# A change to a kernel

A Trainium2 kernel in raw Bass. Each change is traced through the code before it is run; then its result is given, and at the end why.

## The inputs

From the reference program:

~~~python
kernel_name = 'mk_adaln_d1_jaxref_r8_9651f8'
~~~

The reference program's inputs, by name, type and shape:

~~~text
L0_attn_x: float32 [16, 256, 128]
L0_attn_Wq: float32 [128, 128]
L0_attn_bq: float32 [128]
L0_attn_Wk: float32 [128, 128]
L0_attn_bk: float32 [128]
L0_attn_Wv: float32 [128, 128]
L0_attn_bv: float32 [128]
L0_attn_Wo: float32 [128, 128]
L0_attn_bo: float32 [128]
L0_attn_W1: float32 [128, 512]
L0_attn_b1: float32 [512]
L0_attn_W2: float32 [512, 128]
L0_attn_b2: float32 [128]
L0_attn_g1: float32 [128]
L0_attn_beta1: float32 [128]
L0_attn_g2: float32 [128]
L0_attn_beta2: float32 [128]
L0_ffn_W_r: float32 [128, 128]
L0_ffn_W_k: float32 [128, 128]
L0_ffn_W_v: float32 [128, 128]
L0_ffn_mu_r: float32 [128]
L0_ffn_mu_k: float32 [128]
L0_c: float32 [16, 128]
L0_wmod: float32 [128, 768]
~~~

## The kernel

This version passes the check below. Parts that the changes do not touch are left out, as marked.

~~~python
from contextlib import ExitStack
import numpy as np
import concourse.bass as bass
from concourse import mybir
F32 = mybir.dt.float32
BF16 = mybir.dt.bfloat16
ALU = mybir.AluOpType
ACT = mybir.ActivationFunctionType
S, L, D = 16, 256, 128
NC = L // 128
H, DH = 16, 8
FF = 4
# ... lines 13 to 19 stand in the diff
    with ExitStack() as ctx:
        def sb(name, shape, dt=F32):
            return ctx.enter_context(nc.sbuf_tensor(name, shape, dt))
        def sem(name):
            return ctx.enter_context(nc.semaphore(name))
        banks = [ctx.enter_context(nc.psum_tensor(f"bank{i}", [128, 512], F32)) for i in range(8)]
        wq, wk, wv, wo = (sb(n, [128, D]) for n in ("wq", "wk", "wv", "wo"))
        w1 = sb("w1", [128, FF * 128])
        w2 = sb("w2", [128, FF, D])
        wmod = sb("wmod", [128, 6 * D])
        mix_w = sb("mix_w", [128, 3, D])
        mix_wT = sb("mix_wT", [128, 3 * D])
# ... lines 32 to 46 stand in the diff
        gate_sign = sb("gate_sign", [S, 2, D])
        gate_pos = sb("gate_pos", [S, 2, D])
        gate_size = sb("gate_size", [S, 2, D])
        gates = sb("gates", [S, 2, D])
        mod_rows = sb("mod_rows", [S, 4, D])
# ... lines 52 to 60 left out
        x_all = sb("x_all", [128, S * NC, D])
        bv_row = [sb(f"bv_row{p}", [128, D]) for p in range(2)]
        gm_rows = [sb(f"gm_rows{p}", [128, 3, D]) for p in range(2)]
        n1 = [sb(f"n1_{p}", [128, NC, D]) for p in range(2)]
        hT = [sb(f"hT{p}", [128, L]) for p in range(2)]
        exp_k = sb("exp_k", [128, NC, D])
        k_sb = sb("k_sb", [128, NC, D])
        exp_q = sb("exp_q", [128, L])
        qT = sb("qT", [128, L])
        a_sb = sb("a_sb", [128, D + 1])
        wv_mod = sb("wv_mod", [128, D])
        ksum = a_sb[:, D:D + 1]
        kv_raw = sb("kv_raw", [128, D])
        kvs = sb("kvs", [128, D + H])
        den = sb("den", [128, NC, H])
        rden = sb("rden", [128, NC, H])
        att = sb("att", [128, NC, D])
        attT = sb("attT", [128, L])
        ny = sb("ny", [128, NC, D])
        x1T = sb("x1T", [128, L])
        hid = sb("hid", [128, FF, L])
        z1 = sb("z1", [128, NC, D])
# ... lines 83 to 92 stand in the diff
        wv_gate = sb("wv_gate", [128, D])
# ... lines 94 to 103 stand in the diff
        row_loaded, bias_loaded, rows_stored = map(sem, ("row_loaded", "bias_loaded", "rows_stored"))
        bv_in = [sem(f"bv_in{p}") for p in range(2)]
        gm_in = [sem(f"gm_in{p}") for p in range(2)]
# ... lines 107 to 125 stand in the diff
        out_dram = out.rearrange("s (c p) d -> s p c d", p=128)
        def chunked(bank):
            return bank[:, 0:NC * D].rearrange("p (c d) -> p c d", c=NC)
        def steps(eng, step):
            for t in range(STEPS_DEEP + 1):
                step(0, t)
            with eng.Fori(STEPS_DEEP // 2, S // 2 - 1) as j:
                for off in (1, 2):
# ... lines 134 to 139 stand in the diff
            if isinstance(count, int):
                count = min(count, most)
                if count <= 0:
                    return
            eng.wait_ge(signal, count)
        block = ctx.enter_context(nc.Block())
        @block.sync
        def _(sp):
            sp.dma_start(x_all[:, 0:NC, :], x_dram[:, 0:NC, :]).then_inc(x_in[0], 16)
# ... lines 149 to 151 left out
            sp.dma_start(x_all[:, NC:2 * NC, :], x_dram[:, NC:2 * NC, :]).then_inc(x_in[1], 16)
            sp.dma_start(wv[:, :], a["Wv"]).then_inc(wvo_loaded, 16)
            sp.dma_start(wo[:, :], a["Wo"]).then_inc(wvo_loaded, 16)
            sp.dma_start(x_all[:, 2 * NC:4 * NC, :], x_dram[:, 2 * NC:4 * NC, :]).then_inc(x_in[2], 16)
# ... lines 156 to 159 left out
            sp.dma_start(x_all[:, 4 * NC:, :], x_dram[:, 4 * NC:, :]).then_inc(x_in[3], 16)
            sp.wait_ge(dve_setup, 8)
            sp.dma_start(scratch, mod_rows[:, :, :]).then_inc(rows_stored, 16)
            sp.wait_ge(rows_stored, 16)
            def load_bv(j, off):
# ... lines 165 to 167 left out
                need(sp, kvr_ok, s - 1)
                sp.dma_start(bv_row[p][:, :], scratch[bass.ds(s, 1), BV_ROW, :].broadcast_to([128, D])).then_inc(bv_in[p], 16)
            def load_gm(j, off):
# ... lines 171 to 173 left out
                need(sp, wvg_ok, s - 1)
                sp.dma_start(gm_rows[p][:, :, :],
                             scratch[bass.ds(s, 1), G_ROW:, :].broadcast_to([128, 3, D])).then_inc(gm_in[p], 16)
            def store(j, off):
# ... lines 178 to 180 left out
                need(sp, out_ok, s + 1)
                sp.dma_start(out_dram[bass.ds(s, 1), :, :, :].squeeze(0), out_sb[:, :, :]).then_inc(stored, 16)
# ... lines 183 to 188 left out
            sp.wait_ge(stored, 16 * S)
        @block.scalar
        def _(act):
# ... lines 192 to 195 left out
            for i, name in enumerate(("bk", "bq", "bo", "b2")):
                act.dma_start(bias3[:, i, :], a[name].rearrange("(a d) -> a d", a=1).broadcast_to([3, D])).then_inc(bias_loaded, 16)
            for i, name in enumerate(("g2", "beta2", "bv")):
                act.dma_start(row_in[:, i, :], a[name].rearrange("(a d) -> a d", a=1).broadcast_to([S, D])).then_inc(row_loaded, 16)
            act.wait_ge(pe_setup, 1)
            nc.scalar.activation(tanh_c[:, :], banks[0][:, 0:S], ACT.Tanh, scale=0.5).then_inc(act_setup, 1)
            act.wait_ge(pe_setup, 2)
            nc.scalar.activation(vec_cols[:, :], banks[5][:, 0:8], ACT.Copy).then_inc(act_setup, 1)
            act.wait_ge(pe_setup, 6)
            nc.scalar.activation(mix_wT[:, :], banks[7][:, 0:3 * D], ACT.Copy).then_inc(act_setup, 1)
            act.wait_ge(act_setup, 2)
            def col(i):
# ... lines 208 to 234 stand in the diff
                        if f == 2:
                            need(act, w1b_mm, sd + 1)
                        last = nc.scalar.activation(hid[:, f, :], banks[7 if f < 2 else 6][:, (f % 2) * L:(f % 2 + 1) * L],
# ... lines 238 to 256 stand in the diff
            nc.gpsimd.memset(ident[:, :], 0.0).then_inc(const_pool, 1)
            nc.gpsimd.memset(headmask[:, :, :], 1.0).then_inc(const_pool, 1)
            pool.wait_ge(const_pool, 2)
            nc.gpsimd.affine_select(out=ident[:, :], in_=ident[:, :], compare_op=ALU.not_equal, fill=1.0, base=0,
                                    pattern=[[-1, 128]], channel_multiplier=1).then_inc(const_pool, 1)
            nc.gpsimd.affine_select(out=headmask[:, :, :], in_=headmask[:, :, :], compare_op=ALU.is_ge, fill=0.0,
                                    base=0, pattern=[[-DH, H], [0, DH]], channel_multiplier=1).then_inc(const_pool, 1)
            pool.wait_ge(const_pool, 4)
# ... lines 265 to 280 stand in the diff
                    nc.gpsimd.tensor_tensor(out_sb[:, :, :], x2[off % 2][:, :, :], prod[:, :, :],
# ... lines 282 to 298 stand in the diff
                    nc.gpsimd.tensor_tensor(xb[:, :, :], x_all[:, bass.ds(NC * sd, NC), :],
# ... lines 300 to 315 stand in the diff
        def _(dve):
# ... lines 317 to 348 stand in the diff
            dve.wait_ge(const_pool, 5)
            nc.vector.tensor_scalar(bias3[:, 0:2, :], bias3[:, 0:2, :], 1.0, None, ALU.add).then_inc(parts, 1)
            dve.wait_ge(parts, 1)
            nc.vector.tensor_copy(part_hi[:, :, :], bias3[:, :, :]).then_inc(parts, 1)
            dve.wait_ge(parts, 2)
            nc.vector.tensor_tensor(rest1[:, :, :], bias3[:, :, :], part_hi[:, :, :], ALU.subtract).then_inc(parts, 1)
            dve.wait_ge(parts, 3)
            nc.vector.tensor_copy(part_mid[:, :, :], rest1[:, :, :]).then_inc(parts, 1)
            dve.wait_ge(parts, 4)
            nc.vector.tensor_tensor(rest2[:, :, :], rest1[:, :, :], part_mid[:, :, :], ALU.subtract).then_inc(parts, 1)
            dve.wait_ge(parts, 5)
            nc.vector.tensor_copy(part_lo[:, :, :], rest2[:, :, :]).then_inc(parts, 1)
            nc.vector.tensor_scalar(pick1[:, :, :], part_hi[:, :, :], ident[0:3, 0:1], None, ALU.mult).then_inc(parts, 1)
            dve.wait_ge(parts, 7)
            nc.vector.scalar_tensor_tensor(pick2[:, :, :], part_mid[:, :, :], ident[0:3, 1:2], pick1[:, :, :], ALU.mult,
                                           ALU.add).then_inc(parts, 1)
            dve.wait_ge(parts, 8)
# ... lines 366 to 373 stand in the diff
                raw = banks[2][0:S, 0:2 * D].rearrange("p (k d) -> p k d", k=2)
                nc.vector.tensor_scalar(gate_sign[:, :, :], raw, 0.0, 2.0, ALU.is_ge, ALU.mult)
                nc.vector.tensor_scalar(gate_pos[:, :, :], raw, 0.25, None, ALU.max).then_inc(dve_setup, 1)
                dve.wait_ge(dve_setup, 4)
                nc.vector.scalar_tensor_tensor(gate_size[:, :, :], raw, -1.0, gate_pos[:, :, :], ALU.mult,
                                               ALU.max).then_inc(dve_setup, 1)
                dve.wait_ge(dve_setup, 5)
                nc.vector.scalar_tensor_tensor(gates[:, :, :], gate_sign[:, :, :], -1.0, gate_size[:, :, :], ALU.add,
                                               ALU.mult).then_inc(dve_setup, 1)
                dve.wait_ge(dve_setup, 6)
                nc.vector.tensor_tensor(mod_rows[:, G_ROW, :], gates[:, 0, :], row_in[:, 0, :], ALU.mult)
                nc.vector.tensor_tensor(mod_rows[:, GB_ROW, :], gates[:, 0, :], row_in[:, 1, :], ALU.mult)
# ... lines 386 to 486 stand in the diff
            pe.wait_ge(const_pool, 5)
            pe.wait_ge(c_loaded, 16)
            nc.tensor.transpose(banks[0][:, 0:S], c_in[:, :], ident[0:S, 0:S]).then_inc(pe_setup, 1)
            pe.wait_ge(vec_loaded, 80)
            nc.tensor.transpose(banks[5][:, 0:8], vec_rows[:, :], ident[0:8, 0:8]).then_inc(pe_setup, 1)
            pe.wait_ge(dve_setup, 2)
            pe.wait_ge(wmod_loaded, 16)
            for i, chunk in enumerate((1, 4, 0, 3)):
                last = nc.tensor.matmul(banks[1][:, i * S:(i + 1) * S], wmod[:, chunk * D:(chunk + 1) * D], siluT[:, :],
                                        start=True, stop=True)
            last.then_inc(pe_setup, 1)
            for i, chunk in enumerate((2, 5)):
                last = nc.tensor.matmul(banks[2][0:S, i * D:(i + 1) * D], siluT[:, :], wmod[:, chunk * D:(chunk + 1) * D],
                                        start=True, stop=True)
# ... lines 501 to 507 stand in the diff
            last.then_inc(pe_setup, 1)
            pe.wait_ge(kq_loaded, 32)
            pe.wait_ge(w1_loaded, 16)
            pe.wait_ge(w2_loaded, 16)
            pe.wait_ge(parts, 9)
            pe.wait_ge(act_setup, 3)
            wrT, wkT = mix_wT[:, 0:D], mix_wT[:, D:2 * D]
            def transpose_in(bank, tile, signal):
                for c in range(NC):
                    last = nc.tensor.transpose(bank[:, c * 128:(c + 1) * 128], tile[:, c, :], ident[:, :])
                last.then_inc(signal, 1)
            def bias_into(bank, i):
                nc.tensor.matmul(chunked(bank), ones3[:, 0:128], bias_parts[:, i:i + 1, :].broadcast_to([3, NC, D]),
                                 start=True, stop=False)
            def residual_into(bank, tileT, c):
                return nc.tensor.matmul(bank[:, c * D:(c + 1) * D], tileT[:, c * 128:(c + 1) * 128], ident[:, :],
                                        start=False, stop=False, is_transpose=RES_TRANSPOSE)
            def feed_forward_out(f0, f1):
                for f in range(f0, f1):
                    for c in range(NC):
                        last = nc.tensor.matmul(banks[6][:, c * D:(c + 1) * D], hid[:, f, c * 128:(c + 1) * 128], w2[:, f, :],
                                                start=False, stop=(f == FF - 1 and c == NC - 1))
                return last
            def step(j, off):
                t = 2 * j + off
                sa, sb_, sd, sc, se = t, t - 1, t - 2, t - 3, t - 4
                if live(j, off):
# ... lines 535 to 552 stand in the diff
                    need(pe, wvg_ok, se + 1)
                    need(pe, kvr_ok, se + 4)
                    for c in range(NC):
                        last = nc.tensor.matmul(banks[3][:, c * D:(c + 1) * D], ksqT[:, c * 128:(c + 1) * 128], wv_gate[:, :],
                                                start=True, stop=True)
                    last.then_inc(v_mm, 1)
                if live(j, off):
                    need(pe, hT_ok, sa + 1)
                    need(pe, k_ok, sa)
                    bias_into(banks[4], 0)
                    for c in range(NC):
                        last = nc.tensor.matmul(banks[4][:, c * D:(c + 1) * D], hT[off % 2][:, c * 128:(c + 1) * 128],
                                                wk[:, :], start=False, stop=(c == NC - 1))
                    last.then_inc(k_mm, 1)
                    need(pe, q_ok, sa)
                    need(pe, tanh_ok, sa - 3)
# ... lines 569 to 577 stand in the diff
                    need(pe, reluk_ok, sd - 1)
                    for f in range(2):
                        last = nc.tensor.matmul(banks[7][:, f * L:(f + 1) * L], w1[:, f * 128:(f + 1) * 128], x1T[:, :],
                                                start=True, stop=True)
                    last.then_inc(w1a_mm, 1)
                    need(pe, z1_ok, sd)
                    for f in range(2):
# ... lines 585 to 602 stand in the diff
                        need(pe, prod_ok, se + 1)
                    else:
                        need(pe, kvr_ok, sa)
                    for c in range(NC):
                        nc.tensor.matmul(banks[3][:, 0:D], n1[off % 2][:, c, :], k_sb[:, c, :], start=(c == 0),
                                         stop=(c == NC - 1))
                    for c in range(NC):
# ... lines 610 to 615 stand in the diff
                    for c in range(NC):
                        residual_into(banks[6], x1T, c)
                    feed_forward_out(0, 2)
                if live(j, off):
                    need(pe, a_ok, sa + 1)
                    need(pe, wvm_ok, sa + 1)
                    nc.tensor.matmul(banks[3][:, 0:D], a_sb[:, 0:D], wv_mod[:, :], start=True, stop=True).then_inc(kv_mm, 1)
                if live(j, off - 2):
# ... lines 624 to 636 stand in the diff
_INS = {f"L0_attn_{n}": n for n in _NAMES}
_INS |= {f"L0_ffn_{n}": n for n in ("W_r", "W_k", "W_v", "mu_r", "mu_k")}
_INS |= {"L0_c": "c", "L0_wmod": "wmod"}
def kernel(**inputs):
# ... lines 641 to 644 left out
    for name, short in _INS.items():
        arr = np.ascontiguousarray(inputs[name])
        arrays[f"in_{name}"] = arr
        aps[short] = nc.dram_tensor(f"in_{name}", arr.shape, mybir.dt.from_np(arr.dtype), kind="ExternalInput").ap()
    out = nc.dram_tensor("out", (S, L, D), F32, kind="ExternalOutput").ap()
    scratch = nc.dram_tensor("mod_rows_dram", (S, 4, D), F32, kind="Internal").ap()
# ... lines 651 to 653 left out
~~~

## The check

Each version is built for the chip and then run in the instruction-level simulator with its race detector on. The run must end, and the outputs must be finite and agree with the reference within bounds. A version can fail by a data race, a semaphore race, a deadlock, NaN or inf, wrong values, a read of memory that it has not written, or a refusal by the build. The simulator fills memory that was never written with NaN and refuses most reads of bytes that still belong to an earlier tile. The race detector takes semaphore waits and drains, with what follows from them, as order. Queue order serves between TensorE's matmuls and transposes, except in the row-tile case below; on another engine it does not order a compute instruction's write after an earlier compute instruction's read, whatever the distance. It also counts as data races, when nothing orders them, two engines on one PSUM bank and 32-partition quadrant, reads included; two matmuls from different row tiles of one tiling mode into one bank and quadrant; and two Pool instructions in which different Q7 cores both read or both write the same 16 partitions, the cores being counted from each operand's start partition. A wait on an engine's compute instruction covers its earlier compute instructions. Most reads of SBUF or PSUM bytes last written under another tensor's name are refused, padding included.

## Change 1, to the kernel above

~~~diff
--- before.py
+++ after.py
@@ -13,7 +13,7 @@
 EPS_ATTN = 1e-6
 EPS_LN = 1e-5
 STEPS_DEEP = 4
-CA, CB, SA, SB = range(4)
+CA, CB, SA, SB, MOVE, KEEP, FIRST, KINDS = 0, 1, 2, 3, 4, 6, 8, 10
 BV_ROW, G_ROW, GB_ROW, GATE_ROW = range(4)
 ROWS = ("bq", "g1", "beta1", "b1", "mu_r", "mu_k")
 def build(nc, a, out, scratch):
@@ -32,15 +32,15 @@
         ident = sb("ident", [128, 128])
         ones = sb("ones", [128, 1])
         headmask = sb("headmask", [128, H, DH])
-        power = sb("power", [128, NC])
-        eps = sb("eps", [128, NC])
+        power = sb("power", [128, 3 * NC])
+        eps = sb("eps", [128, 3 * NC])
         ones3 = sb("ones3", [3, L], BF16)
         neg1 = sb("neg1", [128, 1])
         c_in = sb("c_in", [S, D])
         tanh_c = sb("tanh_c", [128, S])
         silu2 = sb("silu2", [128, S])
         siluT = sb("siluT", [128, S])
-        modT = sb("modT", [128, 4 * S])
+        modT = sb("modT", [128, KINDS, S])
         vec_rows = sb("vec_rows", [8, 128])
         vec_cols = sb("vec_cols", [128, 8])
         row_in = sb("row_in", [S, 3, D])
@@ -83,10 +83,8 @@
         xb = sb("xb", [128, NC, D])
         x2 = [sb(f"x2_{p}", [128, NC, D]) for p in range(2)]
         n3 = sb("n3", [128, NC, D])
-        h2T = sb("h2T", [128, 1 + L])
-        diff = sb("diff", [128, L])
-        xrT = sb("xrT", [128, L])
-        xkT = sb("xkT", [128, L])
+        keepT = sb("keepT", [128, 2, L])
+        mixT = sb("mixT", [128, 2, L])
         tanh_r = sb("tanh_r", [128, NC, D])
         relu_k = sb("relu_k", [128, L])
         ksqT = sb("ksqT", [128, L])
@@ -94,10 +92,11 @@
         prod = sb("prod", [128, NC, D])
         out_sb = sb("out_sb", [128, NC, D])
         NORMS = ("n1", "ny", "z", "n3")
-        stats = {n: sb(f"stats_{n}", [128, NC, 6]) for n in NORMS}
-        mv = {n: sb(f"mv_{n}", [128, NC, 2]) for n in NORMS}
-        vare = {n: sb(f"vare_{n}", [128, NC]) for n in NORMS}
-        rstd = {n: sb(f"rstd_{n}", [128, NC]) for n in NORMS}
+        chunks = {"n1": S * NC, "ny": NC, "z": NC, "n3": NC}
+        stats = {n: sb(f"stats_{n}", [128, chunks[n], 6]) for n in NORMS}
+        mv = {n: sb(f"mv_{n}", [128, chunks[n], 2]) for n in NORMS}
+        vare = {n: sb(f"vare_{n}", [128, chunks[n]]) for n in NORMS}
+        rstd = {n: sb(f"rstd_{n}", [128, chunks[n]]) for n in NORMS}
         x_in = [sem(f"x_in{i}") for i in range(4)]
         c_loaded, wmod_loaded, vec_loaded, kq_loaded = map(sem, ("c_loaded", "wmod_loaded", "vec_loaded", "kq_loaded"))
         wvo_loaded, w1_loaded, w2_loaded, mix_loaded = map(sem, ("wvo_loaded", "w1_loaded", "w2_loaded", "mix_loaded"))
@@ -107,19 +106,19 @@
         stored = sem("stored")
         const_pool, const_dve = sem("const_pool"), sem("const_dve")
         pe_setup, act_setup, dve_setup = sem("pe_setup"), sem("act_setup"), sem("dve_setup")
-        parts = sem("parts")
+        parts, shift_cols = sem("parts"), sem("shift_cols")
         (hT_mm, u_mm, x1T_mm, v_mm, k_mm, q_mm, attT_mm, w1a_mm, w1b_mm, h2T_mm, y_mm, aks_mm, z_mm, r_mm,
          kk_mm, kv_mm) = map(sem, ("hT_mm u_mm x1T_mm v_mm k_mm q_mm attT_mm w1a_mm w1b_mm h2T_mm y_mm aks_mm "
                                    "z_mm r_mm kk_mm kv_mm").split())
-        (hT_ok, x1T_ok, expk_ok, expq_ok, attT_ok, hida_ok, hidb_ok, h2T_ok, a_ok, tanh_ok, reluk_ok) = map(
-            sem, "hT_ok x1T_ok expk_ok expq_ok attT_ok hida_ok hidb_ok h2T_ok a_ok tanh_ok reluk_ok".split())
-        (n1_ok, ny_ok, n3_ok, k_ok, q_ok, wvm_ok, kvr_ok, den_ok, rden_ok, att_ok, z1_ok, x2_ok, mix_ok,
-         prod_ok) = map(sem, ("n1_ok ny_ok n3_ok k_ok q_ok wvm_ok kvr_ok den_ok rden_ok att_ok z1_ok x2_ok mix_ok "
+        (hT_ok, x1T_ok, wvm_ok, expk_ok, expq_ok, attT_ok, hida_ok, hidb_ok, keep_ok, a_ok, tanh_ok, reluk_ok, ksq_ok) = map(
+            sem, ("hT_ok x1T_ok wvm_ok expk_ok expq_ok attT_ok hida_ok hidb_ok keep_ok a_ok tanh_ok reluk_ok "
+                 "ksq_ok").split())
+        (n1_ok, ny_ok, n3_ok, k_ok, q_ok, kvr_ok, den_ok, rden_ok, att_ok, z1_ok, x2_ok, mix_ok,
+         prod_ok) = map(sem, ("n1_ok ny_ok n3_ok k_ok q_ok kvr_ok den_ok rden_ok att_ok z1_ok x2_ok mix_ok "
                               "prod_ok").split())
         stats_ok = {n: sem(f"stats_ok_{n}") for n in NORMS}
         mv_ok = {n: sem(f"mv_ok_{n}") for n in NORMS}
-        s16_ok, kv_ok, xb_ok, diff_ok, ksq_ok, wvg_ok, out_ok = map(
-            sem, "s16_ok kv_ok xb_ok diff_ok ksq_ok wvg_ok out_ok".split())
+        s16_ok, kv_ok, xb_ok, wvg_ok, out_ok = map(sem, "s16_ok kv_ok xb_ok wvg_ok out_ok".split())
         vare_ok = {n: sem(f"vare_ok_{n}") for n in NORMS}
         rstd_ok = {n: sem(f"rstd_ok_{n}") for n in NORMS}
         x_dram = a["x"].rearrange("s (c p) d -> p (s c) d", p=128)
@@ -134,6 +133,7 @@
                     step(j, off)
             for t in range(S - 1, S + STEPS_DEEP):
                 step(0, t)
+        batches = [(0, 1), (1, 4), (4, 7), (7, 10), (10, 13), (13, 16)]
         def live(j, off):
             return not isinstance(j, int) or 0 <= off < S
         def need(eng, signal, count, most=S):
@@ -208,27 +208,29 @@
                 return vec_cols[:, i:i + 1]
             g1_col, beta1_col = col(0), col(1)
             act.wait_ge(dve_setup, 3)
+            act.wait_ge(shift_cols, 2)
+            act.wait_ge(wvo_loaded, 32)
+            def mod_col(kind, s):
+                return modT[:, kind, bass.ds(s, 1)]
             def step(j, off):
                 t = 2 * j + off
                 sa, sb_, sd, sc = t, t - 1, t - 2, t - 3
                 if live(j, off):
                     need(act, y_mm, sa - 1)
+                    need(act, kv_mm, sa)
                     need(act, hT_mm, sa + 1)
-                    nc.scalar.activation(hT[off % 2][:, :], banks[0][:, 0:L], ACT.Identity,
-                                         scale=modT[:, bass.ds(CA * S + t, 1)],
-                                         bias=modT[:, bass.ds(SA * S + t, 1)]).then_inc(hT_ok, 1)
+                    nc.scalar.activation(hT[off % 2][:, :], banks[0][:, 0:L], ACT.Identity, scale=mod_col(CA, sa),
+                                         bias=mod_col(SA, sa)).then_inc(hT_ok, 1)
                 if live(j, off - 2):
                     need(act, x1T_mm, sd + 1)
                     nc.scalar.activation(x1T[:, :], banks[2][:, 0:L], ACT.Identity, scale=g1_col,
                                          bias=beta1_col).then_inc(x1T_ok, 1)
                 if live(j, off):
+                    nc.scalar.activation(wv_mod[:, :], wv[:, :], ACT.Copy, scale=mod_col(CA, sa)).then_inc(wvm_ok, 1)
                     need(act, k_mm, sa + 1)
                     nc.scalar.activation(exp_k[:, :, :], chunked(banks[4]), ACT.Exp, bias=neg1[:, :]).then_inc(expk_ok, 1)
                     need(act, q_mm, sa + 1)
                     nc.scalar.activation(exp_q[:, :], banks[5][:, 0:L], ACT.Exp, bias=neg1[:, :]).then_inc(expq_ok, 1)
-                if live(j, off - 1):
-                    need(act, attT_mm, sb_ + 1)
-                    nc.scalar.activation(attT[:, :], banks[0][:, 0:L], ACT.Copy).then_inc(attT_ok, 1)
                 if live(j, off - 2):
                     need(act, w1a_mm, sd + 1)
                     for f in range(FF):
@@ -238,19 +240,26 @@
                                                     ACT.Relu, bias=col(4 + f))
                         if f % 2:
                             last.then_inc(hidb_ok if f == 3 else hida_ok, 1)
-                if live(j, off - 3):
-                    need(act, h2T_mm, sc + 1)
-                    nc.scalar.activation(h2T[:, 1:1 + L], banks[2][:, 0:L], ACT.Identity,
-                                         scale=modT[:, bass.ds(CB * S + sc, 1)],
-                                         bias=modT[:, bass.ds(SB * S + sc, 1)]).then_inc(h2T_ok, 1)
+                if live(j, off - 1):
+                    need(act, attT_mm, sb_ + 1)
+                    nc.scalar.activation(attT[:, :], banks[0][:, 0:L], ACT.Copy).then_inc(attT_ok, 1)
                 if live(j, off):
                     need(act, aks_mm, sa + 1)
                     nc.scalar.activation(a_sb[:, :], banks[3][:, 0:D + 1], ACT.Copy).then_inc(a_ok, 1)
                 if live(j, off - 3):
+                    need(act, mix_ok, sc)
+                    need(act, h2T_mm, sc + 1)
+                    nc.scalar.activation(keepT[:, :, 0:1], modT[:, FIRST:FIRST + 2, bass.ds(sc, 1)], ACT.Copy)
+                    for i in range(2):
+                        last = nc.scalar.activation(keepT[:, i, 1:L], banks[2][:, 0:L - 1], ACT.Identity,
+                                                    scale=mod_col(KEEP + i, sc), bias=mod_col(SB, sc))
+                    last.then_inc(keep_ok, 1)
+                    need(act, kk_mm, sc + 1)
+                    nc.scalar.activation(relu_k[:, :], banks[7][:, 0:L], ACT.Relu).then_inc(reluk_ok, 1)
+                    need(act, reluk_ok, sc + 1)
+                    nc.scalar.activation(ksqT[:, :], relu_k[:, :], ACT.Square).then_inc(ksq_ok, 1)
                     need(act, r_mm, sc + 1)
                     nc.scalar.activation(tanh_r[:, :, :], chunked(banks[5]), ACT.Tanh, scale=0.5).then_inc(tanh_ok, 1)
-                    need(act, kk_mm, sc + 1)
-                    nc.scalar.activation(relu_k[:, :], banks[7][:, 0:L], ACT.Relu).then_inc(reluk_ok, 1)
             steps(act, step)
         @block.gpsimd
         def _(pool):
@@ -265,16 +274,24 @@
             nc.gpsimd.affine_select(out=headmask[:, :, :], in_=headmask[:, :, :], compare_op=ALU.is_ge, fill=0.0,
                                     base=DH - 1, pattern=[[DH, H], [0, DH]], channel_multiplier=-1).then_inc(const_pool, 1)
             pool.wait_ge(const_pool, 5)
-            pool.wait_ge(const_dve, 6)
-            def norm_scale(name, count):
+            pool.wait_ge(const_dve, 5)
+            def norm_scale(name, count, first=0, last=NC):
+                n = last - first
                 need(pool, mv_ok[name], count)
-                nc.gpsimd.tensor_tensor(vare[name][:, :], mv[name][:, :, 1], eps[:, :], ALU.add).then_inc(vare_ok[name], 1)
+                nc.gpsimd.tensor_tensor(vare[name][:, first:last], mv[name][:, first:last, 1], eps[:, 0:n],
+                                        ALU.add).then_inc(vare_ok[name], 1)
                 need(pool, vare_ok[name], count)
-                nc.gpsimd.tensor_tensor(rstd[name][:, :], vare[name][:, :], power[:, :], ALU.pow).then_inc(rstd_ok[name], 1)
-            norm_scale("n1", 1)
+                nc.gpsimd.tensor_tensor(rstd[name][:, first:last], vare[name][:, first:last], power[:, 0:n],
+                                        ALU.pow).then_inc(rstd_ok[name], 1)
+            def batch_scale(i):
+                norm_scale("n1", i + 1, NC * batches[i][0], NC * batches[i][1])
+            batch_scale(0)
+            batch_scale(1)
             def step(j, off):
                 t = 2 * j + off
                 sa, sb_, sd, sc, se = t, t - 1, t - 2, t - 3, t - 4
+                if isinstance(j, int) and t < 4:
+                    batch_scale(2 + t)
                 if live(j, off - 4):
                     need(pool, stored, 16 * se, 16 * S)
                     need(pool, prod_ok, se + 1)
@@ -282,17 +299,6 @@
                                             ALU.add).then_inc(out_ok, 1)
                 if live(j, off - 3):
                     norm_scale("n3", sc + 1)
-                if live(j, off + 1):
-                    norm_scale("n1", sa + 2)
-                if live(j, off - 3):
-                    need(pool, h2T_ok, sc + 1)
-                    nc.gpsimd.tensor_tensor(diff[:, :], h2T[:, 1:1 + L], h2T[:, 0:L], ALU.subtract).then_inc(diff_ok, 1)
-                if live(j, off - 1):
-                    norm_scale("ny", sb_ + 1)
-                if live(j, off):
-                    need(pool, a_ok, sa + 1)
-                    nc.gpsimd.tensor_tensor(kvs[:, D:D + H], headmask[:, :, 0], ksum[:, 0:1].broadcast_to([128, H]),
-                                            ALU.mult).then_inc(s16_ok, 1)
                 if live(j, off - 2):
                     need(pool, x2_ok, sd)
                     need(pool, gm_in[off % 2], 16 * (j + (off - 2) // 2 + 1), 16 * S)
@@ -300,16 +306,21 @@
                                             gm_rows[off % 2][:, GB_ROW - 1:GB_ROW, :].broadcast_to([128, NC, D]),
                                             ALU.add).then_inc(xb_ok, 1)
                 if live(j, off):
+                    need(pool, a_ok, sa + 1)
+                    nc.gpsimd.tensor_tensor(kvs[:, D:D + H], headmask[:, :, 0], ksum.broadcast_to([128, H]),
+                                            ALU.mult).then_inc(s16_ok, 1)
+                if live(j, off - 1):
+                    norm_scale("ny", sb_ + 1)
+                if live(j, off - 3):
+                    need(pool, v_mm, sc)
+                    nc.gpsimd.tensor_tensor(wv_gate[:, :], mix_wT[:, 2 * D:3 * D], gm_rows[(off - 3) % 2][:, GATE_ROW - 1, :],
+                                            ALU.mult).then_inc(wvg_ok, 1)
+                if live(j, off):
                     need(pool, kvr_ok, sa + 1)
                     nc.gpsimd.tensor_tensor(kvs[:, 0:D], kv_raw[:, :], headmask[:, :, :].rearrange("p h d -> p (h d)"),
                                             ALU.mult).then_inc(kv_ok, 1)
                 if live(j, off - 2):
                     norm_scale("z", sd + 1)
-                if live(j, off - 3):
-                    need(pool, reluk_ok, sc + 1)
-                    nc.gpsimd.tensor_tensor(ksqT[:, :], relu_k[:, :], relu_k[:, :], ALU.mult).then_inc(ksq_ok, 1)
-                    nc.gpsimd.tensor_tensor(wv_gate[:, :], mix_wT[:, 2 * D:3 * D], gm_rows[(off - 3) % 2][:, GATE_ROW - 1, :],
-                                            ALU.mult).then_inc(wvg_ok, 1)
             pool.wait_ge(act_setup, 3)
             steps(pool, step)
         @block.vector
@@ -317,32 +328,39 @@
             nc.vector.memset(ones[:, :], 1.0).then_inc(const_dve, 1)
             nc.vector.memset(neg1[:, :], -1.0).then_inc(const_dve, 1)
             nc.vector.memset(ones3[:, :], 1.0).then_inc(const_dve, 1)
-            nc.vector.memset(h2T[:, 0:1], 0.0).then_inc(const_dve, 1)
             nc.vector.memset(eps[:, :], EPS_LN).then_inc(const_dve, 1)
             nc.vector.memset(power[:, :], -0.5).then_inc(const_dve, 1)
-            def norm_stats(name, source):
-                for c in range(NC):
-                    last = nc.vector.bn_stats(stats[name][:, c, :], source(c))
-                last.then_inc(stats_ok[name], 1)
-            def norm_mv(name):
-                for c in range(NC):
-                    last = nc.vector.bn_aggr(mv[name][:, c, :], stats[name][:, c, :])
-                last.then_inc(mv_ok[name], 1)
+            def norm_stats(name, source, first=0, last=NC):
+                for c in range(first, last):
+                    ins = nc.vector.bn_stats(stats[name][:, c, :], source(c))
+                ins.then_inc(stats_ok[name], 1)
+            def norm_mv(name, first=0, last=NC):
+                for c in range(first, last):
+                    ins = nc.vector.bn_aggr(mv[name][:, c, :], stats[name][:, c, :])
+                ins.then_inc(mv_ok[name], 1)
             def normalise(name, dest, source, count, signal):
                 need(dve, rstd_ok[name], count)
                 for c in range(NC):
                     last = nc.vector.tensor_scalar(dest[:, c, :], source(c), mv[name][:, c, 0:1], rstd[name][:, c:c + 1],
                                                    ALU.subtract, ALU.mult)
                 last.then_inc(signal, 1)
-            def x_chunk(j, off):
-                return lambda c: x_all[:, bass.ds(NC * (2 * j + off) + c, 1), :].squeeze(1)
+            def batch_stats(i):
+                first, last = NC * batches[i][0], NC * batches[i][1]
+                norm_stats("n1", lambda c: x_all[:, c, :], first, last)
+                dve.wait_ge(stats_ok["n1"], i + 1)
+                norm_mv("n1", first, last)
+            def normalise_x(j, off):
+                for c in range(NC):
+                    at = bass.ds(NC * (2 * j + off) + c, 1)
+                    last = nc.vector.tensor_scalar(n1[off % 2][:, c, :], x_all[:, at, :].squeeze(1),
+                                                   mv["n1"][:, at, 0], rstd["n1"][:, at], ALU.subtract, ALU.mult)
+                last.then_inc(n1_ok, 1)
             dve.wait_ge(x_in[0], 16)
-            norm_stats("n1", x_chunk(0, 0))
-            dve.wait_ge(stats_ok["n1"], 1)
-            norm_mv("n1")
+            batch_stats(0)
             dve.wait_ge(act_setup, 1)
             nc.vector.scalar_tensor_tensor(silu2[:, :], tanh_c[:, :], 1.0, banks[0][:, 0:S], ALU.add, ALU.mult).then_inc(dve_setup, 1)
-            normalise("n1", n1[0], x_chunk(0, 0), 1, n1_ok)
+            dve.wait_ge(rstd_ok["n1"], 1)
+            normalise_x(0, 0)
             dve.wait_ge(dve_setup, 1)
             nc.vector.tensor_scalar(siluT[:, :], silu2[:, :], 0.5, None, ALU.mult).then_inc(dve_setup, 1)
             dve.wait_ge(bias_loaded, 64)
@@ -366,8 +384,9 @@
             nc.vector.scalar_tensor_tensor(bias_parts[:, :, :], part_lo[:, :, :], ident[0:3, 2:3], pick2[:, :, :], ALU.mult,
                                            ALU.add).then_inc(parts, 1)
             dve.wait_ge(pe_setup, 3)
-            nc.vector.tensor_scalar(modT[:, 0:2 * S], banks[1][:, 0:2 * S], 1.0, None, ALU.add)
-            nc.vector.tensor_copy(modT[:, 2 * S:4 * S], banks[1][:, 2 * S:4 * S]).then_inc(dve_setup, 1)
+            raw_cols = banks[1][:, 0:4 * S].rearrange("p (k s) -> p k s", k=4)
+            nc.vector.tensor_scalar(modT[:, CA:CB + 1, :], raw_cols[:, CA:CB + 1, :], 1.0, None, ALU.add)
+            nc.vector.tensor_copy(modT[:, SA:SB + 1, :], raw_cols[:, SA:SB + 1, :]).then_inc(dve_setup, 1)
             def gate_rows():
                 dve.wait_ge(pe_setup, 4)
                 dve.wait_ge(row_loaded, 48)
@@ -386,101 +405,112 @@
                 nc.vector.tensor_scalar(mod_rows[:, GATE_ROW, :], gates[:, 1, :], 0.5, None, ALU.mult).then_inc(dve_setup, 1)
                 dve.wait_ge(pe_setup, 5)
                 nc.vector.tensor_tensor(mod_rows[:, BV_ROW, :], banks[3][0:S, 0:D], row_in[:, 2, :], ALU.add).then_inc(dve_setup, 1)
+            def shift_columns():
+                dve.wait_ge(act_setup, 2)
+                dve.wait_ge(dve_setup, 3)
+                for i in range(2):
+                    mu = vec_cols[:, 2 + i:3 + i]
+                    nc.vector.tensor_scalar(modT[:, FIRST + i, :], modT[:, SB, :], mu, None, ALU.mult)
+                    last = nc.vector.tensor_scalar(modT[:, MOVE + i, :], modT[:, CB, :], mu, None, ALU.mult)
+                last.then_inc(shift_cols, 1)
+                dve.wait_ge(shift_cols, 1)
+                nc.vector.tensor_tensor(modT[:, KEEP:KEEP + 2, :], modT[:, CB:CB + 1, :].broadcast_to([128, 2, S]),
+                                        modT[:, MOVE:MOVE + 2, :], ALU.subtract).then_inc(shift_cols, 1)
             gate_rows()
+            shift_columns()
+            dve.wait_ge(x_in[1], 16)
+            dve.wait_ge(x_in[2], 16)
+            batch_stats(1)
             def step(j, off):
                 t = 2 * j + off
-                sa, sb_, sd, sc, se = t, t - 1, t - 2, t - 3, t - 4
+                sa, sb_, sc, sd, se = t, t - 1, t - 3, t - 2, t - 4
                 u = banks[1][:, 0:NC * (D + H)].rearrange("p (c e) -> p c e", c=NC)
                 y = chunked(banks[1])
                 z = chunked(banks[6])
+                x2_c = x2[(off - 3) % 2]
                 if live(j, off - 3):
                     need(dve, rstd_ok["z"], sc + 1)
                     for c in range(NC):
                         last = nc.vector.scalar_tensor_tensor(z1[:, c, :], z[:, c, :], mv["z"][:, c, 0:1],
                                                               gm_rows[(off - 3) % 2][:, G_ROW - 1, :], ALU.subtract, ALU.mult)
                     last.then_inc(z1_ok, 1)
+                    need(dve, xb_ok, sc + 1)
+                    need(dve, out_ok, sc - 1)
+                    need(dve, z1_ok, sc + 1)
+                    for c in range(NC):
+                        last = nc.vector.scalar_tensor_tensor(x2_c[:, c, :], z1[:, c, :], rstd["z"][:, c:c + 1],
+                                                              xb[:, c, :], ALU.mult, ALU.add)
+                    last.then_inc(x2_ok, 1)
+                if live(j, off):
+                    need(dve, expk_ok, sa + 1)
+                    nc.vector.scalar_tensor_tensor(k_sb[:, :, :], exp_k[:, :, :], 1.0, chunked(banks[4]), ALU.min,
+                                                   ALU.max).then_inc(k_ok, 1)
+                if live(j, off - 3):
+                    need(dve, x2_ok, sc + 1)
+                    norm_stats("n3", lambda c: x2_c[:, c, :])
+                    need(dve, stats_ok["n3"], sc + 1)
                 if live(j, off - 1):
                     need(dve, u_mm, sb_ + 1)
                     nc.vector.tensor_scalar(den[:, :, :], u[:, :, D:D + H], EPS_ATTN, None, ALU.add).then_inc(den_ok, 1)
                 if live(j, off - 3):
-                    need(dve, z1_ok, sc + 1)
-                    need(dve, xb_ok, sc + 1)
-                    need(dve, out_ok, sc - 1)
-                    for c in range(NC):
-                        last = nc.vector.scalar_tensor_tensor(x2[(off - 3) % 2][:, c, :], z1[:, c, :], rstd["z"][:, c:c + 1],
-                                                              xb[:, c, :], ALU.mult, ALU.add)
-                    last.then_inc(x2_ok, 1)
+                    norm_mv("n3")
                 if live(j, off - 1):
                     need(dve, den_ok, sb_ + 1)
                     nc.vector.reciprocal(rden[:, :, :], den[:, :, :]).then_inc(rden_ok, 1)
+                if live(j, off):
+                    need(dve, expq_ok, sa + 1)
+                    nc.vector.scalar_tensor_tensor(qT[:, :], exp_q[:, :], 1.0, banks[5][:, 0:L], ALU.min,
+                                                   ALU.max).then_inc(q_ok, 1)
+                if live(j, off - 1):
                     need(dve, rden_ok, sb_ + 1)
                     for c in range(NC):
                         last = nc.vector.tensor_tensor(att[:, c, :].rearrange("p (h d) -> p h d", h=H),
                                                        u[:, c, 0:D].rearrange("p (h d) -> p h d", h=H),
                                                        rden[:, c, :].unsqueeze(2).broadcast_to([128, H, DH]), ALU.mult)
                     last.then_inc(att_ok, 1)
-                if live(j, off - 3):
-                    need(dve, x2_ok, sc + 1)
-                    norm_stats("n3", lambda c: x2[(off - 3) % 2][:, c, :])
-                    need(dve, stats_ok["n3"], sc + 1)
                 if live(j, off - 4):
                     need(dve, v_mm, se + 1)
                     need(dve, out_ok, se)
                     nc.vector.scalar_tensor_tensor(prod[:, :, :], tanh_r[:, :, :], 1.0, chunked(banks[3]), ALU.add,
                                                    ALU.mult).then_inc(prod_ok, 1)
                 if live(j, off - 3):
-                    norm_mv("n3")
-                if live(j, off + 1):
-                    if isinstance(j, int) and off < 4:
-                        dve.wait_ge(x_in[(1, 2, 2, 3)[off]], 16)
-                    norm_stats("n1", x_chunk(j, off + 1))
-                    need(dve, stats_ok["n1"], sa + 2)
-                if live(j, off):
-                    need(dve, expk_ok, sa + 1)
-                    nc.vector.scalar_tensor_tensor(k_sb[:, :, :], exp_k[:, :, :], 1.0, chunked(banks[4]), ALU.min,
-                                                   ALU.max).then_inc(k_ok, 1)
-                if live(j, off + 1):
-                    norm_mv("n1")
-                if live(j, off - 3):
                     need(dve, h2T_mm, sc)
-                    normalise("n3", n3, lambda c: x2[(off - 3) % 2][:, c, :], sc + 1, n3_ok)
-                if live(j, off):
-                    need(dve, expq_ok, sa + 1)
-                    nc.vector.scalar_tensor_tensor(qT[:, :], exp_q[:, :], 1.0, banks[5][:, 0:L], ALU.min,
-                                                   ALU.max).then_inc(q_ok, 1)
-                    need(dve, kv_mm, sa)
-                    nc.vector.tensor_scalar(wv_mod[:, :], wv[:, :], modT[:, bass.ds(CA * S + t, 1)], None,
-                                            ALU.mult).then_inc(wvm_ok, 1)
+                    normalise("n3", n3, lambda c: x2_c[:, c, :], sc + 1, n3_ok)
+                if isinstance(j, int) and t < 4:
+                    if t == 0:
+                        dve.wait_ge(x_in[3], 16)
+                    batch_stats(2 + t)
                 if live(j, off - 1):
                     need(dve, y_mm, sb_ + 1)
                     norm_stats("ny", lambda c: y[:, c, :])
                     need(dve, stats_ok["ny"], sb_ + 1)
                 if live(j, off + 1):
                     need(dve, aks_mm, sa)
-                    normalise("n1", n1[(off + 1) % 2], x_chunk(j, off + 1), sa + 2, n1_ok)
+                    if isinstance(j, int) and t < 5:
+                        dve.wait_ge(rstd_ok["n1"], (2, 2, 2, 3, 6)[t])
+                    normalise_x(j, off + 1)
                 if live(j, off - 1):
                     norm_mv("ny")
+                if live(j, off - 3):
+                    need(dve, keep_ok, sc + 1)
+                    for i in range(2):
+                        last = nc.vector.scalar_tensor_tensor(mixT[:, i, :], banks[2][:, 0:L], modT[:, MOVE + i, bass.ds(sc, 1)],
+                                                              keepT[:, i, :], ALU.mult, ALU.add)
+                    last.then_inc(mix_ok, 1)
                 if live(j, off - 1):
                     normalise("ny", ny, lambda c: y[:, c, :], sb_ + 1, ny_ok)
-                if live(j, off - 3):
-                    need(dve, diff_ok, sc + 1)
-                    nc.vector.scalar_tensor_tensor(xrT[:, :], diff[:, :], vec_cols[:, 2:3], h2T[:, 0:L], ALU.mult, ALU.add)
-                    nc.vector.scalar_tensor_tensor(xkT[:, :], diff[:, :], vec_cols[:, 3:4], h2T[:, 0:L], ALU.mult,
-                                                   ALU.add).then_inc(mix_ok, 1)
                 if live(j, off - 2):
                     need(dve, z_mm, sd + 1)
                     norm_stats("z", lambda c: z[:, c, :])
                     need(dve, stats_ok["z"], sd + 1)
                 if live(j, off):
-                    need(dve, kv_mm, sa + 1)
                     need(dve, a_ok, sa + 1)
                     need(dve, bv_in[off % 2], 16 * (j + off // 2 + 1), 16 * S)
-                    nc.vector.scalar_tensor_tensor(kv_raw[:, :], bv_row[off % 2][:, :], ksum[:, 0:1], banks[3][:, 0:D],
+                    need(dve, kv_mm, sa + 1)
+                    nc.vector.scalar_tensor_tensor(kv_raw[:, :], bv_row[off % 2][:, :], ksum, banks[3][:, 0:D],
                                                    ALU.mult, ALU.add).then_inc(kvr_ok, 1)
                 if live(j, off - 2):
                     norm_mv("z")
-            dve.wait_ge(act_setup, 2)
-            dve.wait_ge(wvo_loaded, 32)
             steps(dve, step)
         @block.tensor
         def _(pe):
@@ -501,7 +531,7 @@
             last.then_inc(pe_setup, 1)
             pe.wait_ge(dve_setup, 3)
             pe.wait_ge(wvo_loaded, 32)
-            nc.tensor.matmul(banks[3][0:S, 0:D], modT[:, SA * S:(SA + 1) * S], wv[:, :], start=True, stop=True).then_inc(pe_setup, 1)
+            nc.tensor.matmul(banks[3][0:S, 0:D], modT[:, SA, :], wv[:, :], start=True, stop=True).then_inc(pe_setup, 1)
             pe.wait_ge(mix_loaded, 48)
             for i in range(3):
                 last = nc.tensor.transpose(banks[7][:, i * D:(i + 1) * D], mix_w[:, i, :], ident[:, :])
@@ -535,18 +565,9 @@
                     need(pe, n1_ok, sa + 1)
                     need(pe, attT_ok, sa - 1)
                     transpose_in(banks[0], n1[off % 2], hT_mm)
-                if live(j, off - 1):
-                    need(pe, q_ok, sb_ + 1)
-                    need(pe, s16_ok, sb_ + 1)
-                    need(pe, kv_ok, sb_ + 1)
-                    need(pe, ny_ok, sb_)
-                    for c in range(NC):
-                        last = nc.tensor.matmul(banks[1][:, c * (D + H):(c + 1) * (D + H)], qT[:, c * 128:(c + 1) * 128],
-                                                kvs[:, :], start=True, stop=True)
-                    last.then_inc(u_mm, 1)
                 if live(j, off - 2):
                     need(pe, ny_ok, sd + 1)
-                    need(pe, h2T_ok, sd - 1)
+                    need(pe, mix_ok, sd - 1)
                     transpose_in(banks[2], ny, x1T_mm)
                 if live(j, off - 4):
                     need(pe, ksq_ok, se + 1)
@@ -569,9 +590,14 @@
                     nc.tensor.matmul(banks[5][:, 0:L], bias_parts[:, 1, :], ones3[:, :], start=True, stop=False)
                     nc.tensor.matmul(banks[5][:, 0:L], wq[:, :], hT[off % 2][:, :], start=False, stop=True).then_inc(q_mm, 1)
                 if live(j, off - 1):
-                    need(pe, att_ok, sb_ + 1)
-                    need(pe, hT_ok, sb_ + 2)
-                    transpose_in(banks[0], att, attT_mm)
+                    need(pe, s16_ok, sb_ + 1)
+                    need(pe, kv_ok, sb_ + 1)
+                    need(pe, q_ok, sb_ + 1)
+                    need(pe, ny_ok, sb_)
+                    for c in range(NC):
+                        last = nc.tensor.matmul(banks[1][:, c * (D + H):(c + 1) * (D + H)], qT[:, c * 128:(c + 1) * 128],
+                                                kvs[:, :], start=True, stop=True)
+                    last.then_inc(u_mm, 1)
                 if live(j, off - 2):
                     need(pe, x1T_ok, sd + 1)
                     need(pe, hida_ok, sd)
@@ -585,18 +611,10 @@
                         last = nc.tensor.matmul(banks[6][:, f * L:(f + 1) * L], w1[:, (2 + f) * 128:(3 + f) * 128],
                                                 x1T[:, :], start=True, stop=True)
                     last.then_inc(w1b_mm, 1)
-                if live(j, off - 3):
-                    need(pe, n3_ok, sc + 1)
-                    need(pe, x1T_ok, sc + 2)
-                    transpose_in(banks[2], n3, h2T_mm)
-                if live(j, off - 1):
-                    need(pe, attT_ok, sb_ + 1)
-                    bias_into(banks[1], 2)
-                    for c in range(NC):
-                        residual_into(banks[1], hT[(off - 1) % 2], c)
-                        last = nc.tensor.matmul(banks[1][:, c * D:(c + 1) * D], attT[:, c * 128:(c + 1) * 128], wo[:, :],
-                                                start=False, stop=(c == NC - 1))
-                    last.then_inc(y_mm, 1)
+                if live(j, off - 1):
+                    need(pe, att_ok, sb_ + 1)
+                    need(pe, hT_ok, sb_ + 2)
+                    transpose_in(banks[0], att, attT_mm)
                 if live(j, off):
                     need(pe, k_ok, sa + 1)
                     if live(j, off - 4):
@@ -610,6 +628,18 @@
                         last = nc.tensor.matmul(banks[3][:, D:D + 1], k_sb[:, c, :], ones[:, :], start=(c == 0),
                                                 stop=(c == NC - 1))
                     last.then_inc(aks_mm, 1)
+                if live(j, off - 1):
+                    need(pe, attT_ok, sb_ + 1)
+                    bias_into(banks[1], 2)
+                    for c in range(NC):
+                        residual_into(banks[1], hT[(off - 1) % 2], c)
+                        last = nc.tensor.matmul(banks[1][:, c * D:(c + 1) * D], attT[:, c * 128:(c + 1) * 128], wo[:, :],
+                                                start=False, stop=(c == NC - 1))
+                    last.then_inc(y_mm, 1)
+                if live(j, off - 3):
+                    need(pe, n3_ok, sc + 1)
+                    need(pe, x1T_ok, sc + 2)
+                    transpose_in(banks[2], n3, h2T_mm)
                 if live(j, off - 2):
                     need(pe, hidb_ok, sd + 1)
                     bias_into(banks[6], 3)
@@ -624,13 +654,13 @@
                     feed_forward_out(2, FF).then_inc(z_mm, 1)
                 if live(j, off - 3):
                     need(pe, mix_ok, sc + 1)
+                    need(pe, hida_ok, sc + 2)
+                    nc.tensor.matmul(banks[7][:, 0:L], wkT, mixT[:, 1, :], start=True, stop=True).then_inc(kk_mm, 1)
                     need(pe, q_ok, sc + 4)
                     for c in range(NC):
-                        last = nc.tensor.matmul(banks[5][:, c * D:(c + 1) * D], xrT[:, c * 128:(c + 1) * 128], wrT,
+                        last = nc.tensor.matmul(banks[5][:, c * D:(c + 1) * D], mixT[:, 0, c * 128:(c + 1) * 128], wrT,
                                                 start=True, stop=True)
                     last.then_inc(r_mm, 1)
-                    need(pe, hida_ok, sc + 2)
-                    nc.tensor.matmul(banks[7][:, 0:L], wkT, xkT[:, :], start=True, stop=True).then_inc(kk_mm, 1)
             steps(pe, step)
 RES_TRANSPOSE = True
 _NAMES = ("x", "Wq", "bq", "Wk", "bk", "Wv", "bv", "Wo", "bo", "W1", "b1", "W2", "b2", "g1", "beta1", "g2", "beta2")
~~~

### Trace

1. The diff in order.
 - modT becomes `[128, KINDS, S]`, with MOVE, KEEP and FIRST kinds; `power` and `eps` widen to 6 columns.
 - `h2T`, `diff`, `xrT` and `xkT` give way to `keepT` and `mixT`. The n1 statistics widen to 32 chunks.
 - Semaphores: `shift_cols` and `keep_ok` are new; `diff_ok` and `h2T_ok` go.
 - `batches` has six entries.
 - ACT takes over `wv_mod` and `ksqT`, writes `keepT`, and issues attT after the hid blocks.
 - Pool gets `batch_scale`, loses per-step n1 scaling, diff and ksq, and is reordered.
 - DVE gets `batch_stats`, `normalise_x`, `shift_columns` and a new order; its mix reads bank 2.
 - PE moves u, attT, y, h2T and kk, and waits on `mix_ok` before reusing bank 2.

2. Widths. The largest batch is 3 samples, so 6 chunks, which matches `power[:, 0:n]` with n = 6. Batches (0,1), (1,4), (4,7), (7,10), (10,13), (13,16) cover samples 0 to 15 once. `modT` needs 10 kinds: CA, CB, SA, SB are 0 to 3, MOVE 4 and 5, KEEP 6 and 7, FIRST 8 and 9. The bounds hold.

3. Who writes modT before ACT reads it? `shift_columns` waits for `dve_setup` 3 and `act_setup` 2, writes FIRST and MOVE, and waits for `shift_cols` 1 before KEEP reads MOVE. ACT waits for `shift_cols` 2 and for `wvo_loaded` 32 before reading `wv`. Every byte is written and ordered.

4. `wv_mod` on ACT: is the old value still being read? `need(act, kv_mm, sa)` covers the matmul of sample sa-1, and PE takes the new one after `wvm_ok` sa+1. This closes.

5. `qT` and `kvs` with u moved later. DVE writes qT(sa) after `need(dve, u_mm, sb_ + 1)`, so u(sb_) has read the old one. Pool writes the kvs tail after `a_ok` sa+1, which follows aks_mm(sa), issued on PE after u(sb_). Both are ordered.

6. `a_sb` is rewritten after aks_mm(sa). PE waited for `s16_ok` sb_+1 in u and for `kvr_ok` sa (or `prod_ok` se+1 with the earlier `kvr_ok` se+4) before it, so Pool's and DVE's reads of the old value are done.

7. Bank 2: DVE mix waits for `keep_ok` sc+1, so ACT's reads are finished. PE's x1T(sd) waits for `mix_ok` sd-1; at step t the last mix was sample t-4 = sd-2, count sd-1. The Trainium skill calls any two engines on one bank and quadrant a collision, and these waits separate them.

8. `gm_rows` release: the loader waits for `wvg_ok` s-1, and the product no longer waits for `reluk_ok`. Does it still follow DVE's z1 read? In the same Pool step `norm_scale("n3", sc + 1)` waits for `mv_ok["n3"]` sc+1, which DVE posts after z1(sc). The slot is safe.

9. Batch counts. DVE posts `mv_ok["n1"]`: batch 0 gives 1, batch 1 gives 2 in the prologue, then `batch_stats(2 + t)` in steps 0 to 3 gives 3, 4, 5, 6. Pool's `batch_scale(i)` waits for i+1. DVE's own `rstd_ok["n1"]` waits in steps 0 to 4 are 2, 2, 2, 3, 6: sample 4 at t = 3 needs batch 2 (count 3), and sample 5 at t = 4 also lies in batch 2. The numbers cover the data.

10. Does the position of these batches block Pool? Pool runs `batch_scale(2 + t)` at the top of step t, before all else.
 - t = 0: Pool waits for count 3. DVE reaches `batch_stats(2)` after k_ok(0) and q_ok(0), which need ACT and PE only. It goes on.
 - t = 1: Pool waits for 4. DVE first needs u_mm 1, which needs `s16_ok` 1 and `kv_ok` 1, both from Pool step 0. It goes on.
 - t = 2: Pool waits for 5. DVE needs u_mm 2, fed by Pool step 1. It goes on.

11. t = 3, where `live(0, 0)` makes the n3 chain live for the first time with sc = 0. Pool starts with `batch_scale(5)`, which executes `need(pool, mv_ok["n1"], 6)`. DVE stands at five increments on entering step 3. It does z1(0) and x2(0) (rstd z and xb come from Pool step 2), k, stats n3, den, mv n3, rden, q and att. Then comes `normalise("n3", n3, ..., sc + 1, n3_ok)`, whose first line is `need(dve, rstd_ok[name], count)` with count 1. Only after it stands `if isinstance(j, int) and t < 4:` with `batch_stats(5)`.

12. Can `rstd_ok["n3"]` reach 1 otherwise? Its sole increment is in Pool's `norm_scale("n3", sc + 1)`, in the same Pool step and below `batch_scale(5)`. Can `mv_ok["n1"]` reach 6 otherwise? Its sole increments are in `norm_mv("n1", ...)`, and the sixth is `batch_stats(5)`, behind the DVE wait. `need` turns both integer counts into real waits: min(1, 16) = 1 and min(6, 16) = 6. `steps` calls `step(0, 3)` statically for both engines. So Pool waits for DVE and DVE waits for Pool: a closed cycle, independent of timing. The Trainium skill describes a hang as an unsatisfiable set of semaphore waits, and this is one.

13. The remaining places. PE and ACT in step 3 come to rest behind it: PE's h2T(0) needs `n3_ok` 1. The `ksqT` square waits for its own `reluk_ok`, and its old reader v(se) precedes `kk_mm` sc+1 on PE; this closes. The order of kk before r has its waits `hida_ok` sc+2 and `q_ok` sc+4 met by earlier work. The left-out SP lines are loads and loop arithmetic and do not post either semaphore of the cycle.

14. Weighing. Accesses traced in steps 0 to 2 are ordered and written first, so nothing found should stop the run earlier. The Pool and DVE cycle in step 3 is met on every schedule. The forecast is a deadlock at `mv_ok["n1"]` 6 against `rstd_ok["n3"]` 1.

Verdict before the run: it deadlocks (chance of passing: 2 in 100).

### Result

The version deadlocked.

~~~text
DeadlockException: Deadlock detected!
simulate(): machine quiescent with 27 timeline(s) still parked — deadlock:
  core 0 I-1017: parked on SemWait { wait: SyncWait { sync_type: semaphore, id: 189, ant_name: Some("rstd_ok_n3"), wait_mode: sem_ge_imm, wait_value: Some(1), wait_reg: None }, receive_overhead_ns: 7 }
  core 0 I-1691: parked on SemWait { wait: SyncWait { sync_type: semaphore, id: 158, ant_name: Some("n3_ok"), wait_mode: sem_ge_imm, wait_value: Some(1), wait_reg: None }, receive_overhead_ns: 12 }
  core 0 I-252: parked on SemWait { wait: SyncWait { sync_type: semaphore, id: 136, ant_name: Some("h2T_mm"), wait_mode: sem_ge_imm, wait_value: Some(1), wait_reg: None }, receive_overhead_ns: 8 }
[cut]
~~~

## Trying a fix

Steps 11 and 12 found it: `rstd_ok_n3` at 1 is DVE's wait, `n3_ok` at 1 PE's, `h2T_mm` at 1 ACT's; the rest is cut. Pool must scale n3 before its batch. Separately, `prod` lacks `tanh_ok` in the tail, since ACT's `tanh_r` now follows `ksqT`.

~~~diff
--- before.py
+++ after.py
@@ -291,6 +291,4 @@
                 t = 2 * j + off
                 sa, sb_, sd, sc, se = t, t - 1, t - 2, t - 3, t - 4
-                if isinstance(j, int) and t < 4:
-                    batch_scale(2 + t)
                 if live(j, off - 4):
                     need(pool, stored, 16 * se, 16 * S)
@@ -300,4 +298,6 @@
                 if live(j, off - 3):
                     norm_scale("n3", sc + 1)
+                if isinstance(j, int) and t < 4:
+                    batch_scale(2 + t)
                 if live(j, off - 2):
                     need(pool, x2_ok, sd)
@@ -471,4 +471,5 @@
                 if live(j, off - 4):
                     need(dve, v_mm, se + 1)
+                    need(dve, tanh_ok, se + 1)
                     need(dve, out_ok, se)
                     nc.vector.scalar_tensor_tensor(prod[:, :, :], tanh_r[:, :, :], 1.0, chunked(banks[3]), ALU.add,
~~~

In step 3 DVE posts `mv_ok["n3"]` 1 from earlier Pool work, Pool answers with `rstd_ok["n3"]` 1, and DVE reaches `batch_stats(5)`. The sixth `rstd_ok["n1"]` still precedes step 4's wait. The added `tanh_ok` wait asks only for ACT's previous step, so it closes no cycle, and it orders `prod` where no `expk_ok` wait is live. The risk left is a race in steps never reached before. Chance of passing: 85 in 100.

The patched version passed the check.

The run confirms that both cycle waits are now met and that nothing later fails; it was not made on a chip. The patch cures the deadlock. Pool's own wait for `mv_ok["n1"]` 6 is not among the printed messages, so that half of the cycle rests on the code and on the patched run. The `tanh_ok` wait was not tested alone, so its need rests on the code. Only the order in step 3 really changes, where Pool's batch now follows the n3 scaling: the batches end with step 3, and neither the n3 scaling before step 3 nor the `out_sb` sum before step 4 is live. "Pool must scale n3 before its batch" is too strong: moving DVE's `batch_stats(2 + t)` above `normalise("n3", ...)` would also break the cycle.

## Why change 1 failed

The deciding rule is that an engine's stream does not pass its own unmet wait. Before the change Pool ran `norm_scale("n3", sc + 1)` ahead of `norm_scale("n1", sa + 2)`, so DVE's n3 wait did not depend on later n1 statistics. A chip would hang too: the Trainium skill's page on hangs names unsatisfiable semaphore waits as a cause.

For `prod` the rule is the check's: a wait on a compute instruction covers that engine's earlier compute instructions, with what follows from the waits before it, but not later instructions. Formerly `tanh_r` preceded `relu_k` on ACT, so `reluk_ok`, then `ksq_ok` and `v_mm`, covered it.

The trace in hindsight. Steps 11 and 12 decided it and hold. Step 10's claim that steps 0 to 2 go on fits the printed waits, which belong to the first n3 chain. An omission: the moved `tanh_r` activation was not traced. While sample sa is live, DVE's `expk_ok` wait for sa + 1 covers the previous step's tanh, because ACT issues `exp_k` later. From step 16 on that wait is gone, and by the code `prod` is unordered after `tanh_r`. No run showed this race: the first stopped in step 3, and the patched version already had the `tanh_ok` wait.

To carry over. When once-per-kernel work is placed inside the first pipeline steps of two engines, compare its place against every handshake between them in each of those steps, above all the step in which a later stage first becomes live. When an activation moves behind the one whose semaphore used to cover it, trace its readers again, the last steps included.
